# A change to a kernel

A Trainium2 kernel in Tile for eight cores. Each change is traced through the code before it is run; then its result is given, and at the end why.

## The inputs

From the reference program:

~~~python
kernel_name = 'mk_seq_postln_d1_jaxref_r8_f053d9'
~~~

The reference program's inputs, by name, type and shape, before any split over the cores:

~~~text
L0_attn_q: bfloat16 [4, 512, 128]
L0_attn_Wq: bfloat16 [128, 128]
L0_attn_Wk: bfloat16 [128, 128]
L0_attn_Wv: bfloat16 [128, 128]
L0_attn_Wo: bfloat16 [128, 128]
L0_attn_bo: bfloat16 [128]
L0_ffn_Wqkv: bfloat16 [6, 128, 3072]
L0_ffn_q_scale: bfloat16 [6, 64]
L0_ffn_k_scale: bfloat16 [6, 64]
L0_ffn_Wo: bfloat16 [6, 1024, 128]
L0_ffn_ln_g: bfloat16 [6, 128]
L0_ffn_ln_b: bfloat16 [6, 128]
L0_ffn_W1: bfloat16 [6, 128, 682]
L0_ffn_b1: bfloat16 [6, 682]
L0_ffn_W2: bfloat16 [6, 341, 128]
L0_ffn_b2: bfloat16 [6, 128]
~~~

## The kernel

This version passes the check below.

~~~python
import math
import numpy as np
from concourse import bass, mybir
AF = mybir.ActivationFunctionType
ALU = mybir.AluOpType
AX = mybir.AxisListType
F32 = mybir.dt.float32
BF16 = mybir.dt.bfloat16
PSUM = bass.MemoryType.PSUM
NL = 6
DI = 341
def input_shard_spec():
    return {}
def _slopes():
    start = 2.0 ** (-(2.0 ** (-(math.log2(16) - 3))))
    return [start * start**i for i in range(16)]
def _rotary(n, centre):
    half = np.arange(0, 64, 2, dtype=np.float64)
    inv = 1.0 / 10000.0 ** (half / 64)
    t = np.arange(n, dtype=np.float64) - centre
    fr = np.concatenate([inv, inv])[:, None] * t[None, :]
    base = (half + 0.4 * 64) / (1.4 * 64)
    base = np.concatenate([base, base])
    sc = base[:, None] ** (t[None, :] / 16.0)
    return np.cos(fr), np.sin(fr), sc
def slow_consts(nc):
    c, s, sc = _rotary(512, 256)
    p = np.zeros((64, 64), np.float32)
    for d in range(32):
        p[d + 32, d] = -1.0
        p[d, d + 32] = 1.0
    rel = np.abs(np.arange(512)[:, None] - np.arange(512)[None, :]).astype(np.float32)
    i = np.arange(512)[:, None]
    j = np.arange(512)[None, :]
    msk = np.where((j <= i) & (i - j <= 32), 0.0, 1.0).astype(np.float32)
    arr = {
        "s_rot": np.stack([c * sc, s * sc, c / sc, s / sc], 1).astype(np.float32),
        "s_perm": p,
        "s_rel": rel,
        "s_msk": msk,
        "s_id": np.eye(128, dtype=np.float32),
    }
    return {k: nc.inline_tensor(v, name=k) for k, v in arr.items()}
def slow_path(tc, ins, out):
    nc = tc.nc
    cd = slow_consts(nc)
    slopes = _slopes()
    with (
        tc.tile_pool(name="z_c", bufs=1) as cp,
        tc.tile_pool(name="z_w", bufs=1) as wp,
        tc.tile_pool(name="z_t", bufs=1) as sp,
        tc.tile_pool(name="z_p", bufs=1, space=PSUM) as pp,
    ):
        ldc = nc.sync.dma_start
        rot = cp.tile([64, 4, 512], F32, name="z_rot")
        ldc(out=rot[:], in_=cd["s_rot"][:, :, :])
        perm = cp.tile([64, 64], F32, name="z_perm")
        ldc(out=perm[:], in_=cd["s_perm"][:, :])
        rel = cp.tile([128, 4, 512], F32, name="z_rel")
        ldc(out=rel[:], in_=cd["s_rel"][:, :].rearrange("(a p) j -> p a j", p=128))
        msk = cp.tile([128, 4, 512], F32, name="z_msk")
        ldc(out=msk[:], in_=cd["s_msk"][:, :].rearrange("(a p) j -> p a j", p=128))
        idf = cp.tile([128, 128], F32, name="z_idf")
        ldc(out=idf[:], in_=cd["s_id"][:, :])
        idb = cp.tile([128, 128], BF16, name="z_idb")
        nc.vector.tensor_copy(idb[:], idf[:])
        avg = cp.tile([128, 128], F32, name="z_avg")
        nc.vector.memset(avg[:], 1.0 / 128)
        ones = cp.tile([64, 64], F32, name="z_one")
        nc.vector.memset(ones[:], 1.0)
        eps = cp.tile([128, 1], F32, name="z_eps")
        nc.vector.memset(eps[:], 1e-5)
        lnb = cp.tile([128, 1], F32, name="z_lnb")
        nc.vector.memset(lnb[:], 0.5 * 20 * math.log(2.0))
        x = cp.tile([128, 512], F32, name="z_x")
        x1 = cp.tile([128, 512], F32, name="z_x1")
        xb = cp.tile([128, 512], BF16, name="z_xb")
        xs = cp.tile([128, 512], F32, name="z_xs")
        att = cp.tile([128, 4, 1024], BF16, name="z_att")
        att_t = cp.tile([128, 8, 512], BF16, name="z_attT")
        v = cp.tile([128, 4, 1024], BF16, name="z_v")
        def psum(i, shape=(128, 512), dt=F32):
            return pp.tile(list(shape), dt, name="z_ps%d" % i)
        def layer_norm(src, dst, g=None, b=None):
            mu = psum(0)
            nc.tensor.matmul(mu[:], avg[:], src[:], start=True, stop=True)
            d = sp.tile([128, 512], F32, name="z_d")
            nc.vector.tensor_tensor(d[:], src[:], mu[:], op=ALU.subtract)
            sq = sp.tile([128, 512], F32, name="z_sq")
            nc.vector.tensor_tensor(sq[:], d[:], d[:], op=ALU.mult)
            var = psum(1)
            nc.tensor.matmul(var[:], avg[:], sq[:], start=True, stop=True)
            r = sp.tile([128, 512], F32, name="z_r")
            nc.scalar.activation(r[:], var[:], AF.Ln, bias=eps[:])
            nc.scalar.activation(r[:], r[:], AF.Exp, scale=-0.5)
            if g is None:
                nc.vector.tensor_tensor(dst[:], d[:], r[:], op=ALU.mult)
            else:
                nc.vector.tensor_tensor(d[:], d[:], r[:], op=ALU.mult)
                nc.vector.tensor_scalar(dst[:], d[:], g, b, op0=ALU.mult, op1=ALU.add)
        def attention(qt, kt, h, dh, tab, coef):
            for a in range(4):
                s_ps = psum(2)
                nc.tensor.matmul(s_ps[:], qt[:, a * 128 : (a + 1) * 128], kt[:], start=True, stop=True)
                s = sp.tile([128, 512], F32, name="z_s")
                nc.vector.scalar_tensor_tensor(s[:], tab[:, a, :], coef, s_ps[:], op0=ALU.mult, op1=ALU.add)
                m = sp.tile([128, 1], F32, name="z_m")
                nc.vector.reduce_max(m[:], s[:], axis=AX.X, negate=True)
                p = sp.tile([128, 512], BF16, name="z_pr")
                l = sp.tile([128, 1], F32, name="z_l")
                nc.scalar.activation(p[:], s[:], AF.Exp, bias=m[:], accum_out=l[:])
                pt_ps = psum(3, (128, 4, 128), BF16)
                for c in range(4):
                    nc.tensor.transpose(pt_ps[:, c, :], p[:, c * 128 : (c + 1) * 128], idb[:])
                pt = sp.tile([128, 4, 128], BF16, name="z_pt")
                nc.vector.tensor_copy(pt[:], pt_ps[:])
                o = psum(4, (128, 64))
                for c in range(4):
                    nc.tensor.matmul(
                        o[:, :dh], pt[:, c, :], v[:, c, h * dh : (h + 1) * dh], start=c == 0, stop=c == 3
                    )
                rl = sp.tile([128, 1], F32, name="z_rl")
                nc.vector.reciprocal(rl[:], l[:])
                nc.vector.tensor_scalar(att[:, a, h * dh : (h + 1) * dh], o[:, :dh], rl[:], None, op0=ALU.mult)
        def project_out(w, nch):
            for c in range(nch):
                for a in range(4):
                    t = psum(5, (128, 128), BF16)
                    nc.tensor.transpose(t[:], att[:, a, c * 128 : (c + 1) * 128], idb[:])
                    nc.vector.tensor_copy(att_t[:, c, a * 128 : (a + 1) * 128], t[:])
            y = psum(6)
            for c in range(nch):
                nc.tensor.matmul(y[:], w[:, c, :], att_t[:, c, :], start=c == 0, stop=c == nch - 1)
            return y
        def shifted(src, dst):
            nc.vector.tensor_copy(dst[0:64, :], src[0:64, :])
            nc.vector.tensor_copy(dst[64:128, 1:512], src[64:128, 0:511])
            nc.vector.memset(dst[64:128, 0:1], 0.0)
        with tc.For_i(0, 4, 1) as b:
            xin = wp.tile([128, 4, 128], BF16, name="z_xin")
            nc.sync.dma_start(
                out=xin[:],
                in_=ins["L0_attn_q"][bass.ds(b, 1), :, :].rearrange("o (a p) c -> p (o a) c", p=128),
            )
            for a in range(4):
                t = psum(5, (128, 128), BF16)
                nc.tensor.transpose(t[:], xin[:, a, :], idb[:])
                nc.vector.tensor_copy(x[:, a * 128 : (a + 1) * 128], t[:])
            nc.vector.tensor_copy(xb[:], x[:])
            w4 = []
            for n in ("Wq", "Wk", "Wv", "Wo"):
                wl = wp.tile([128, 1, 128], BF16, name="z_l0" + n)
                nc.sync.dma_start(out=wl[:, 0, :], in_=ins["L0_attn_" + n][:, :])
                t = psum(5, (128, 128), BF16)
                nc.tensor.transpose(t[:], wl[:, 0, :], idb[:])
                wt = wp.tile([128, 1, 128], BF16, name="z_l0t" + n)
                nc.vector.tensor_copy(wt[:, 0, :], t[:])
                w4.append(wt)
            bo = wp.tile([128, 1], BF16, name="z_bo")
            nc.sync.dma_start(out=bo[:], in_=ins["L0_attn_bo"][:].rearrange("(p o) -> p o", o=1))
            bof = wp.tile([128, 1], F32, name="z_bof")
            nc.vector.tensor_copy(bof[:], bo[:])
            for a in range(4):
                vp = psum(1)
                nc.tensor.matmul(vp[:, :128], xb[:, a * 128 : (a + 1) * 128], w4[2][:, 0, :], start=True, stop=True)
                nc.vector.tensor_copy(v[:, a, :128], vp[:, :128])
            for h in range(16):
                qk = []
                for n in range(2):
                    ps = psum(n)
                    nc.tensor.matmul(ps[:8, :], w4[n][:, 0, h * 8 : h * 8 + 8], xb[:], start=True, stop=True)
                    t = sp.tile([8, 512], BF16, name="z_q%d" % n)
                    nc.vector.tensor_scalar(t[:], ps[:8, :], 1.0 if n else 8**-0.5, None, op0=ALU.mult)
                    qk.append(t)
                attention(qk[0], qk[1], h, 8, rel, -slopes[h])
            y = project_out(w4[3], 1)
            nc.vector.scalar_tensor_tensor(x1[:], y[:], bof[:], x[:], op0=ALU.add, op1=ALU.add)
            layer_norm(x1, x)
            nc.vector.tensor_copy(x1[:], x[:])
            with tc.For_i(0, NL, 1) as i:
                lw = lambda n: ins["L0_ffn_" + n]
                wqkv = wp.tile([128, 3072], BF16, name="z_wqkv")
                nc.sync.dma_start(out=wqkv[:], in_=lw("Wqkv")[bass.ds(i, 1), :, :].rearrange("o p c -> p (o c)"))
                wo = wp.tile([128, 8, 128], BF16, name="z_wo")
                nc.sync.dma_start(
                    out=wo[:], in_=lw("Wo")[bass.ds(i, 1), :, :].rearrange("o (a p) c -> p (o a) c", p=128)
                )
                w1 = wp.tile([128, 2 * DI], BF16, name="z_w1")
                nc.sync.dma_start(out=w1[:], in_=lw("W1")[bass.ds(i, 1), :, :].rearrange("o p c -> p (o c)"))
                w2 = wp.tile([128, 3, 128], BF16, name="z_w2")
                cs = ((0, 128), (128, 128), (256, 85))
                for c, (o, n) in enumerate(cs):
                    nc.sync.dma_start(
                        out=w2[:n, c, :], in_=lw("W2")[bass.ds(i, 1), o : o + n, :].rearrange("o p c -> p (o c)")
                    )
                vb = wp.tile([128, 16], BF16, name="z_vb")
                nc.vector.memset(vb[:], 0.0)
                def col(k, name, o, n):
                    nc.sync.dma_start(
                        out=vb[:n, k : k + 1], in_=lw(name)[bass.ds(i, 1), o : o + n].rearrange("o p -> p o")
                    )
                col(0, "ln_g", 0, 128)
                col(1, "ln_b", 0, 128)
                col(2, "b2", 0, 128)
                col(3, "q_scale", 0, 64)
                col(4, "k_scale", 0, 64)
                for c, (o, n) in enumerate(cs):
                    col(5 + c, "b1", o, n)
                    col(8 + c, "b1", DI + o, n)
                vf = wp.tile([128, 16], F32, name="z_vf")
                nc.vector.tensor_copy(vf[:], vb[:])
                shifted(x, xb)
                for a in range(4):
                    for hh in range(2):
                        vp = psum(1)
                        nc.tensor.matmul(
                            vp[:],
                            xb[:, a * 128 : (a + 1) * 128],
                            wqkv[:, 2048 + hh * 512 : 2560 + hh * 512],
                            start=True,
                            stop=True,
                        )
                        nc.vector.tensor_copy(v[:, a, hh * 512 : hh * 512 + 512], vp[:])
                for h in range(16):
                    qk = []
                    for n in range(2):
                        ps = psum(0)
                        o = n * 1024 + h * 64
                        nc.tensor.matmul(ps[:64, :], wqkv[:, o : o + 64], xb[:], start=True, stop=True)
                        qr = sp.tile([64, 512], F32, name="z_qr")
                        nc.scalar.activation(qr[:], ps[:64, :], AF.Copy)
                        sq = sp.tile([64, 512], F32, name="z_q2")
                        nc.vector.tensor_tensor(sq[:], qr[:], qr[:], op=ALU.mult)
                        ss = psum(1)
                        nc.tensor.matmul(ss[:64, :], ones[:], sq[:], start=True, stop=True)
                        r = sp.tile([64, 512], F32, name="z_qn")
                        nc.vector.tensor_scalar(r[:], ss[:64, :], 1e-24, None, op0=ALU.max)
                        nc.scalar.activation(r[:], r[:], AF.Ln, scale=2.0**20)
                        nc.scalar.activation(r[:], r[:], AF.Exp, scale=-0.5, bias=lnb[:64, :])
                        nc.vector.scalar_tensor_tensor(
                            qr[:], qr[:], vf[:64, 3 + n : 4 + n], r[:], op0=ALU.mult, op1=ALU.mult
                        )
                        pr = psum(7)
                        nc.tensor.matmul(pr[:64, :], perm[:], qr[:], start=True, stop=True)
                        t1 = sp.tile([64, 512], F32, name="z_t1")
                        nc.vector.tensor_tensor(t1[:], pr[:64, :], rot[:, 2 * n + 1, :], op=ALU.mult)
                        nc.vector.tensor_tensor(qr[:], qr[:], rot[:, 2 * n, :], op=ALU.mult)
                        t = sp.tile([64, 512], F32, name="z_qq%d" % n)
                        nc.vector.scalar_tensor_tensor(
                            t[:], qr[:], 1.0, t1[:], op0=ALU.mult, op1=ALU.add
                        )
                        if n == 0:
                            nc.vector.tensor_scalar(t[:], t[:], 8.0, None, op0=ALU.mult)
                        qk.append(t)
                    attention(qk[0], qk[1], h, 64, msk, -1e30)
                y = project_out(wo, 8)
                nc.vector.tensor_tensor(x[:], y[:], x[:], op=ALU.add)
                shifted(x, xs)
                layer_norm(xs, xb, vf[:, 0:1], vf[:, 1:2])
                hs = []
                for c, (o, n) in enumerate(cs):
                    g_ps = psum(0)
                    nc.tensor.matmul(g_ps[:n, :], w1[:, DI + o : DI + o + n], xb[:], start=True, stop=True)
                    g = sp.tile([128, 512], F32, name="z_g")
                    nc.scalar.activation(g[:n, :], g_ps[:n, :], AF.Gelu, bias=vf[:n, 8 + c : 9 + c])
                    a_ps = psum(1)
                    nc.tensor.matmul(a_ps[:n, :], w1[:, o : o + n], xb[:], start=True, stop=True)
                    hm = sp.tile([128, 512], BF16, name="z_h%d" % c)
                    nc.vector.scalar_tensor_tensor(
                        hm[:n, :], a_ps[:n, :], vf[:n, 5 + c : 6 + c], g[:n, :], op0=ALU.add, op1=ALU.mult
                    )
                    hs.append(hm)
                y2 = psum(6)
                for c, (o, n) in enumerate(cs):
                    nc.tensor.matmul(y2[:], w2[:n, c, :], hs[c][:n, :], start=c == 0, stop=c == 2)
                nc.vector.scalar_tensor_tensor(x[:], y2[:], vf[:, 2:3], x[:], op0=ALU.add, op1=ALU.add)
            nc.vector.tensor_tensor(x[:], x[:], x1[:], op=ALU.add)
            layer_norm(x, xb)
            res = sp.tile([128, 4, 128], BF16, name="z_res")
            for a in range(4):
                t = psum(5, (128, 128), BF16)
                nc.tensor.transpose(t[:], xb[:, a * 128 : (a + 1) * 128], idb[:])
                nc.vector.tensor_copy(res[:, a, :], t[:])
            nc.sync.dma_start(
                out=out[bass.ds(b, 1), :, :].rearrange("o (a p) c -> p (o a) c", p=128), in_=res[:]
            )
def kernel(tc, ins, outs):
    slow_path(tc, ins, outs[0])
~~~

## The check

Each version is built for the chip and then run in the instruction-level simulator with its race detector on. The run must end, and the outputs must be finite and agree with the reference within bounds. A version can fail by a data race, a semaphore race, a deadlock, NaN or inf, wrong values, a read of memory that it has not written, or a refusal by the build. The simulator fills memory that was never written with NaN and refuses most reads of bytes that still belong to an earlier tile. Tile gives a tile its slot at its first write; tiles of one tag take their slots in the order in which the code first writes them, while other ready work may be reordered; a deadlock over slots is found when the kernel is built. The race detector takes semaphore waits and drains, with what follows from them, as order. Queue order serves between TensorE's matmuls and transposes, except in the row-tile case below; on another engine it does not order a compute instruction's write after an earlier compute instruction's read, whatever the distance. It also counts as data races, when nothing orders them, two engines on one PSUM bank and 32-partition quadrant, reads included; two matmuls from different row tiles of one tiling mode into one bank and quadrant; and two Pool instructions in which different Q7 cores both read or both write the same 16 partitions, the cores being counted from each operand's start partition. A wait on an engine's compute instruction covers its earlier compute instructions. Most reads of SBUF or PSUM bytes last written under another tensor's name are refused, padding included.

## Change 1, to the kernel above

~~~diff
--- before.py
+++ after.py
@@ -1,4 +1,5 @@
 import math
+import ml_dtypes
 import numpy as np
 from concourse import bass, mybir
 AF = mybir.ActivationFunctionType
@@ -6,6 +7,7 @@
 AX = mybir.AxisListType
 F32 = mybir.dt.float32
 BF16 = mybir.dt.bfloat16
+BF = ml_dtypes.bfloat16
 PSUM = bass.MemoryType.PSUM
 NL = 6
 DI = 341
@@ -284,5 +286,593 @@
             nc.sync.dma_start(
                 out=out[bass.ds(b, 1), :, :].rearrange("o (a p) c -> p (o a) c", p=128), in_=res[:]
             )
+def _slope8(h):
+    return 2.0 ** (-0.5 * (h - 2))
+def _hi_lo(v):
+    hi = np.asarray(v, np.float64).astype(BF).astype(np.float64)
+    return hi, (np.asarray(v, np.float64) - hi).astype(BF).astype(np.float64)
+def fast_consts():
+    i = np.arange(128)
+    iden = np.eye(128)
+    cm = np.eye(128) - 1.0 / 128
+    avg = np.full((128, 128), 1.0 / 128)
+    diag = np.concatenate([np.eye(128) * 2.0 ** (1 - m) for m in range(9)], 1)
+    t1 = -2.0 * np.maximum(i[:, None] - i[None, :], 0)
+    t2 = -2.0 * np.maximum(i[None, :] - i[:, None], 0)
+    tt = []
+    for t in (t1, t2):
+        hi, lo = _hi_lo(t * math.sqrt(2.0))
+        tt += [t, hi, lo]
+    qtab = np.zeros((128, 4, 256))
+    ktab = np.zeros((2, 128, 4, 512))
+    pos = np.arange(256)
+    for h in range(16):
+        hg, g = divmod(h, 4)
+        hi, lo = _hi_lo(_slope8(h))
+        r = 32 * g + 8
+        for n, v in enumerate((pos, pos, hi, lo, hi, lo)):
+            qtab[r + n, hg, :] = v
+        for half in range(2):
+            sg = 1.0 if half == 0 else -1.0
+            al = np.concatenate([np.full(128, -1.0), np.full(128, 1.0), np.full(256, sg)])
+            be = -al * np.concatenate([pos, pos])
+            ga = np.concatenate([np.zeros(256), np.full(256, -256.0)])
+            for n, v in enumerate((al * hi, al * lo, be, be, ga, ga)):
+                ktab[half, r + n, hg, :] = v
+    blk = np.zeros((128, 2, 32))
+    selr = np.zeros((128, 2, 128))
+    for q in range(2):
+        for par in range(2):
+            blk[64 * par : 64 * par + 64, q, 2 * q + par] = 1.0
+            for g in range(4):
+                selr[32 * g + 2 * q + par, q, 64 * par : 64 * par + 64] = 1.0
+    oneh = np.ones((128, 2, 32))
+    oneh[:, 0, 1] = 0.0
+    oneh[:, 1, :] = 0.0
+    oneh[:, 1, 1] = 1.0
+    perm = np.zeros((128, 128))
+    for par in range(2):
+        for d in range(32):
+            perm[64 * par + d + 32, 64 * par + d] = -1.0
+            perm[64 * par + d, 64 * par + d + 32] = 1.0
+    c, s, sc = _rotary(290, 145)
+    rot = np.stack([np.concatenate([a, a], 0) for a in (c * sc, s * sc, c / sc, s / sc)], 1)
+    msk = np.zeros((2, 128, 2, 86))
+    j = np.arange(128)[:, None]
+    q = np.arange(86)[None, :]
+    bad = (j < q) | (j > q + 32) | (j >= 118)
+    msk[:, :, :, :] = np.where(bad, -1e30, 0.0)[None, :, None, :]
+    msk[0, :, 0, :] = np.where(bad | ((j < 34) & (q >= 2)), -1e30, 0.0)
+    flat = lambda a: np.asarray(a).reshape(128, -1)
+    early = np.concatenate([flat(a) for a in (iden, cm, avg, qtab, diag, np.stack(tt, 1))], 1).astype(BF)
+    late = np.concatenate([flat(a) for a in (perm, blk, selr, oneh, rot)], 1).astype(BF)
+    half = np.concatenate([ktab.reshape(2, 128, -1), msk.reshape(2, 128, -1)], 2).astype(BF)
+    flag = np.stack([np.zeros((128, 1)), np.ones((128, 1))]).astype(np.float32)
+    return early, late, half, flag
+CH = ((0, 128), (128, 128), (256, 85))
+SET_LN_EXP = "natural_log_exp_and_others"
 def kernel(tc, ins, outs):
-    slow_path(tc, ins, outs[0])
+    nc = tc.nc
+    out = outs[0]
+    with tc.tile_pool(name="keep", bufs=1) as keep:
+        flag = fast_path(tc, ins, out, keep)
+        bad = nc.values_load(flag[0:1, 0:1], min_val=0, max_val=1 << 20)
+    with tc.If(bad > 0):
+        slow_path(tc, ins, out)
+def fast_path(tc, ins, out, keep):
+    nc = tc.nc
+    V, A, P, T = nc.vector, nc.scalar, nc.gpsimd, nc.tensor
+    early_np, late_np, half_np, flag_np = fast_consts()
+    early_d = nc.inline_tensor(early_np, name="c_early")
+    late_d = nc.inline_tensor(late_np, name="c_late")
+    half_d = nc.inline_tensor(half_np, name="c_half")
+    flag_d = nc.inline_tensor(flag_np, name="c_flag")
+    flag = keep.tile([1, 1], mybir.dt.int32, name="badflag")
+    with (
+        tc.tile_pool(name="c", bufs=1) as cp,
+        tc.tile_pool(name="w", bufs=1) as wp,
+        tc.tile_pool(name="t", bufs=2) as sp,
+        tc.tile_pool(name="b", bufs=1) as bp,
+        tc.tile_pool(name="u", bufs=6) as up,
+        tc.tile_pool(name="r", bufs=4) as rp_,
+        tc.tile_pool(name="psw", bufs=3, space=PSUM) as pw,
+        tc.tile_pool(name="psn", bufs=2, space=PSUM) as pn,
+    ):
+        pid = nc.sync.partition_id()
+        half = pid % 2
+        bat = pid // 2
+        pid_v = nc.vector.partition_id()
+        slot = (pid_v // 2) * 2
+        xt = cp.tile([128, 4, 128], BF16, name="xt")
+        q_in = ins["L0_attn_q"]
+        nc.sync.dma_start(
+            out=xt[:, 0:2, :], in_=q_in[bass.ds(bat, 1), bass.ds(half * 256, 256), :].rearrange("o (a p) c -> p (o a) c", p=128)
+        )
+        nc.sync.dma_start(
+            out=xt[:, 2:4, :], in_=q_in[bass.ds(bat, 1), bass.ds(256 - half * 256, 256), :].rearrange("o (a p) c -> p (o a) c", p=128)
+        )
+        wst = cp.tile([128, 4, 128], BF16, name="wst")
+        for n, k in enumerate(("Wq", "Wk", "Wv", "Wo")):
+            nc.scalar.dma_start(out=wst[:, n, :], in_=ins["L0_attn_" + k][:, :])
+        early = cp.tile([128, early_np.shape[1]], BF16, name="early")
+        nc.scalar.dma_start(out=early[:, 0:384], in_=early_d[:, 0:384])
+        nc.scalar.dma_start(out=early[:, 384:], in_=early_d[:, 384:])
+        hc = cp.tile([128, half_np.shape[2]], BF16, name="hc")
+        nc.sync.dma_start(out=hc[:], in_=half_d[bass.ds(half, 1), :, :].rearrange("o p c -> p (o c)"))
+        fl = cp.tile([128, 1], F32, name="fl")
+        nc.sync.dma_start(out=fl[:], in_=flag_d[bass.ds(half, 1), :, :].rearrange("o p c -> p (o c)"))
+        late = cp.tile([128, late_np.shape[1]], BF16, name="late")
+        nc.sync.dma_start(out=late[:], in_=late_d[:, :])
+        vst = cp.tile([67, 128], BF16, name="vst")
+        P.memset(vst[:], 0.0)
+        f = lambda n: ins["L0_ffn_" + n]
+        nc.sync.dma_start(out=vst[0:6, :], in_=f("ln_g")[:, :])
+        nc.sync.dma_start(out=vst[6:12, :], in_=f("ln_b")[:, :])
+        nc.sync.dma_start(out=vst[12:18, :], in_=f("b2")[:, :])
+        for d in range(2):
+            nc.sync.dma_start(out=vst[18:24, 64 * d : 64 * d + 64], in_=f("q_scale")[:, :])
+            nc.sync.dma_start(out=vst[24:30, 64 * d : 64 * d + 64], in_=f("k_scale")[:, :])
+        for s in range(2):
+            for c, (o, n) in enumerate(CH):
+                r = 30 + 6 * (3 * s + c)
+                nc.sync.dma_start(out=vst[r : r + 6, 0:n], in_=f("b1")[:, s * DI + o : s * DI + o + n])
+        nc.sync.dma_start(out=vst[66:67, :], in_=ins["L0_attn_bo"][:].rearrange("(o c) -> o c", o=1))
+        wqkv, wo, w1, w2 = [], [], [], []
+        for l in range(NL):
+            a = wp.tile([128, 3072], BF16, name="wqkv%d" % l)
+            nc.sync.dma_start(out=a[:], in_=f("Wqkv")[l])
+            b = wp.tile([128, 8, 128], BF16, name="wo%d" % l)
+            nc.sync.dma_start(out=b[:], in_=f("Wo")[l].rearrange("(a p) c -> p a c", p=128))
+            c = wp.tile([128, 2 * DI], BF16, name="w1%d" % l)
+            nc.sync.dma_start(out=c[:], in_=f("W1")[l])
+            d = wp.tile([128, 3, 128], BF16, name="w2%d" % l)
+            nc.sync.dma_start(out=d[:, 0:2, :], in_=f("W2")[l, 0:256, :].rearrange("(a p) c -> p a c", p=128))
+            nc.sync.dma_start(out=d[0:85, 2, :], in_=f("W2")[l, 256:341, :])
+            wqkv.append(a)
+            wo.append(b)
+            w1.append(c)
+            w2.append(d)
+        e = 0
+        def take(t, n, shape=None):
+            nonlocal e
+            v = t[:, e : e + n]
+            e += n
+            return v if shape is None else v.rearrange("p (a b) -> p a b", a=shape)
+        iden, cm, avg = take(early, 128), take(early, 128), take(early, 128)
+        qtab = take(early, 1024, 4)
+        diag = take(early, 9 * 128, 9)
+        ttab = take(early, 6 * 128, 6)
+        e = 0
+        perm = take(late, 128)
+        blk = take(late, 64, 2)
+        selr = take(late, 256, 2)
+        oneh = take(late, 64, 2)
+        rot = take(late, 4 * 290, 4)
+        e = 0
+        ktab = take(hc, 2048, 4)
+        mask = take(hc, 172, 2)
+        eps = cp.tile([128, 1], F32, name="eps")
+        V.memset(eps[:], 1e-5)
+        lnb_k = cp.tile([128, 1], F32, name="lnb_k")
+        V.memset(lnb_k[:], 10 * math.log(2.0))
+        lnb_q = cp.tile([128, 1], F32, name="lnb_q")
+        V.memset(lnb_q[:], 13 * math.log(2.0))
+        smax = cp.tile([128, 258], F32, name="smax")
+        P.memset(smax[:], 0.0)
+        smin = cp.tile([128, 258], F32, name="smin")
+        P.memset(smin[:], 0.0)
+        every = [cp.tile([128, 8, 34], BF16, name="every%d" % l) for l in range(NL)]
+        gath = cp.tile([128, 8, 258], BF16, name="gath")
+        def wide(name="wide"):
+            return pw.tile([128, 2, 512], F32, name="wide")
+        def narrow():
+            return pn.tile([128, 512], F32, name="narrow")
+        last_act = [None]
+        def ln_exp_table():
+            ins_ = A.preload_act_table_set(SET_LN_EXP)
+            return ins_
+        def copy(eng, o, i):
+            if eng is A:
+                A.activation(o, i, AF.Copy)
+            else:
+                eng.tensor_copy(o, i)
+        def track(src, n):
+            P.tensor_tensor(smax[:, :n], smax[:, :n], src, op=ALU.add)
+            low = sp.tile([128, 258], F32, name="low")
+            P.tensor_scalar(low[:, :n], src, 2.0**-60, None, op0=ALU.is_lt)
+            P.tensor_tensor(smin[:, :n], smin[:, :n], low[:, :n], op=ALU.add)
+        def plain_ln(src, dst):
+            xb_ = sp.tile([128, 256], BF16, name="ln_xb")
+            V.tensor_copy(xb_[:], src)
+            mu = narrow()
+            T.matmul(mu[:, :256], avg, xb_[:], start=True, stop=True)
+            d = sp.tile([128, 256], F32, name="ln_d")
+            V.tensor_tensor(d[:], src, mu[:, :256], op=ALU.subtract)
+            sq = sp.tile([128, 256], BF16, name="ln_sq")
+            V.tensor_tensor(sq[:], d[:], d[:], op=ALU.mult)
+            var = narrow()
+            T.matmul(var[:, :256], avg, sq[:], start=True, stop=True)
+            r = sp.tile([128, 256], F32, name="ln_r")
+            A.activation(r[:], var[:, :256], AF.Ln, bias=eps[:])
+            A.activation(r[:], r[:], AF.Exp, scale=-0.5)
+            V.tensor_tensor(dst, d[:], r[:], op=ALU.mult)
+        with tc.collective(
+            replica_groups=[list(range(8))], shared_outs=[t[:] for t in every] + [gath[:]], sems=NL + 1
+        ) as cc:
+            ln_exp_table()
+            tp = narrow()
+            tpb = tp[:].bitcast(BF16)
+            for a in range(4):
+                T.transpose(tpb[:, a * 128 : a * 128 + 128], xt[:, a, :], iden)
+            xb = cp.tile([128, 512], BF16, name="xb")
+            V.tensor_copy(xb[:], tpb[:, 0:512])
+            x0 = cp.tile([128, 256], F32, name="x0")
+            A.activation(x0[:], tpb[:, 0:256], AF.Copy)
+            tw = narrow()
+            twb = tw[:].bitcast(BF16)
+            for a in range(4):
+                T.transpose(twb[:, a * 128 : a * 128 + 128], wst[:, a, :], iden)
+            wpad = cp.tile([128, 2, 4, 4, 32], BF16, name="wpad")
+            P.memset(wpad[:], 0.0)
+            for n in range(2):
+                V.tensor_copy(
+                    wpad[:, n, :, :, 0:8],
+                    twb[:, n * 128 : n * 128 + 128].rearrange("p (a g d) -> p a g d", a=4, g=4),
+                )
+            wvo = cp.tile([128, 2, 128], BF16, name="wvo")
+            V.tensor_copy(wvo[:], twb[:, 256:512].rearrange("p (a c) -> p a c", a=2))
+            tv = narrow()
+            tvb = tv[:].bitcast(BF16)
+            T.transpose(tvb[:, 0:67], vst[:, :], iden[0:67, 0:67])
+            vec = cp.tile([128, 67], F32, name="vec")
+            A.activation(vec[:], tvb[:, 0:67], AF.Copy)
+            def wp_of(n, hg):
+                return wpad[:, n, hg, :, :].rearrange("p g d -> p (g d)")
+            q0 = cp.tile([128, 4, 256], BF16, name="q0")
+            for m in range(2):
+                w = wide()
+                for s in range(2):
+                    T.matmul(w[:, s, :256], wp_of(0, 2 * m + s), xb[:, 0:256], start=True, stop=True)
+                V.tensor_tensor(
+                    q0[:, 2 * m : 2 * m + 2, :], w[:, :, :256], qtab[:, 2 * m : 2 * m + 2, :], op=ALU.add
+                )
+            k0 = cp.tile([128, 4, 512], BF16, name="k0")
+            for m in range(2):
+                w = wide()
+                for s in range(2):
+                    T.matmul(w[:, s, :], wp_of(1, 2 * m + s), xb[:], start=True, stop=True)
+                V.tensor_tensor(k0[:, 2 * m : 2 * m + 2, :], w[:], ktab[:, 2 * m : 2 * m + 2, :], op=ALU.add)
+            v0 = cp.tile([128, 4, 16, 9], BF16, name="v0")
+            P.memset(v0[:, :, :, 8:9], 1.0)
+            vp = narrow()
+            for a in range(4):
+                T.matmul(
+                    vp[:, a * 128 : a * 128 + 128], xb[:, a * 128 : a * 128 + 128], wvo[:, 0, :], start=True, stop=True
+                )
+            V.tensor_copy(v0[:, :, :, 0:8], vp[:].rearrange("p (a h d) -> p a h d", a=4, h=16))
+            o0 = pn.tile([128, 2, 16, 16], F32, name="narrow")
+            isq = 8**-0.5
+            for hg in range(4):
+                for gp in range(2):
+                    p0 = sp.tile([128, 2, 4, 256], BF16, name="p0")
+                    for kp in range(2):
+                        w = wide()
+                        wv = w[:].rearrange("p s (t q) -> p s t q", t=2)
+                        for t in range(2):
+                            kt = 2 * kp + t
+                            for s in range(2):
+                                r = 32 * (2 * gp + s)
+                                T.matmul(
+                                    wv[:, s, t, :],
+                                    k0[r : r + 32, hg, kt * 128 : kt * 128 + 128],
+                                    q0[r : r + 32, hg, :],
+                                    start=True,
+                                    stop=True,
+                                    tile_position=(r, 0),
+                                )
+                            if kp == 0:
+                                for s in range(2):
+                                    h = 4 * hg + 2 * gp + s
+                                    if h % 2 == 0:
+                                        m, tabs = (h - 2) // 2, (3 * t,)
+                                    else:
+                                        m, tabs = (h - 1) // 2, (3 * t + 1, 3 * t + 2)
+                                    for n, tb in enumerate(tabs):
+                                        T.matmul(
+                                            wv[:, s, t, t * 128 : t * 128 + 128],
+                                            diag[:, m + 1, :],
+                                            ttab[:, tb, :],
+                                            start=False,
+                                            stop=True,
+                                            skip_group_check=True,
+                                        )
+                        A.activation(
+                            p0[:, :, 2 * kp : 2 * kp + 2, :].rearrange("p s t q -> p s (t q)"), w[:], AF.Exp, scale=isq
+                        )
+                    for s in range(2):
+                        h = 4 * hg + 2 * gp + s
+                        for qt in range(2):
+                            for kt in range(4):
+                                T.matmul(
+                                    o0[:, qt, h, 0:9],
+                                    p0[:, s, kt, qt * 128 : qt * 128 + 128],
+                                    v0[:, kt, h, :],
+                                    start=kt == 0,
+                                    stop=kt == 3,
+                                    skip_group_check=True,
+                                )
+            sum0 = sp.tile([128, 2, 16], F32, name="sum0")
+            V.tensor_copy(sum0[:], o0[:, :, :, 8])
+            track(sum0[:].rearrange("p a h -> p (a h)"), 32)
+            rec0 = sp.tile([128, 2, 16], F32, name="rec0")
+            V.reciprocal(rec0[:], sum0[:])
+            a0 = sp.tile([128, 2, 16, 8], BF16, name="a0")
+            V.tensor_tensor(
+                a0[:], o0[:, :, :, 0:8], rec0[:].unsqueeze(3).broadcast_to([128, 2, 16, 8]), op=ALU.mult
+            )
+            ta = narrow()
+            tab = ta[:].bitcast(BF16)
+            for a in range(2):
+                T.transpose(tab[:, a * 128 : a * 128 + 128], a0[:, a, :, :].rearrange("p h d -> p (h d)"), iden)
+            at = sp.tile([128, 256], BF16, name="at")
+            V.tensor_copy(at[:], tab[:, 0:256])
+            y0 = narrow()
+            T.matmul(y0[:, :256], wvo[:, 1, :], at[:], start=True, stop=True)
+            xp = sp.tile([128, 256], F32, name="xp")
+            V.scalar_tensor_tensor(xp[:], y0[:, :256], vec[:, 66:67], x0[:], op0=ALU.add, op1=ALU.add)
+            x1 = cp.tile([128, 256], F32, name="x1")
+            plain_ln(xp[:], x1[:])
+            X = sp.tile([128, 258], F32, name="X")
+            V.tensor_copy(X[:, 2:258], x1[:])
+            for l in range(NL):
+                snd = sp.tile([128, 34], BF16, name="snd")
+                V.tensor_copy(snd[:], X[:, 224:258])
+                cc.remote_dma_broadcast_einops(every[l][:], snd[:], remote_sem=cc.sems[l], repeat="R p f -> S p R f")
+                cc.wait_inc(cc.sems[l], 16, acquire=[every[l][:]])
+                xs = sp.tile([128, 300], BF16, name="xs")
+                P.memset(xs[:, 290:300], 0.0)
+                P.memset(xs[64:128, 0:1], 0.0)
+                V.tensor_copy(xs[0:64, 34:290], X[0:64, 2:258])
+                V.tensor_copy(xs[64:128, 35:290], X[64:128, 2:257])
+                hal = sp.tile([128, 34], F32, name="hal")
+                V.tensor_scalar(
+                    hal[:], every[l][:, bass.ds(slot, 1), :].rearrange("p o f -> p (o f)"), fl[:], None, op0=ALU.mult
+                )
+                V.tensor_copy(xs[0:64, 0:34], hal[0:64, :])
+                V.tensor_copy(xs[64:128, 1:35], hal[64:128, :])
+                V.tensor_copy(X[:, 0:2], hal[:, 32:34])
+                dd = []
+                for n in range(2):
+                    d = sp.tile([128, 2, 128], BF16, name="dd%d" % n)
+                    V.tensor_scalar(
+                        d[:, 0, :], iden, vec[:, 18 + 6 * n + l : 19 + 6 * n + l], None, op0=ALU.mult
+                    )
+                    V.tensor_scalar(
+                        d[:, 1, :], perm, vec[:, 18 + 6 * n + l : 19 + 6 * n + l], None, op0=ALU.mult
+                    )
+                    dd.append(d)
+                qk = []
+                for n, (c0, nt) in enumerate(((32, 258), (0, 290))):
+                    us, sqs = [], []
+                    fin = bp.tile([128, 8, nt + 10 * n], BF16, name="fin%d" % n)
+                    if n:
+                        P.memset(fin[:, :, 290:300], 0.0)
+                    rc = rot[:, 2 * n, c0 : c0 + nt].unsqueeze(1).broadcast_to([128, 2, nt])
+                    rs = rot[:, 2 * n + 1, c0 : c0 + nt].unsqueeze(1).broadcast_to([128, 2, nt])
+                    for m in range(4):
+                        w = wide()
+                        for s in range(2):
+                            p = 2 * m + s
+                            T.matmul(
+                                w[:, s, :nt],
+                                wqkv[l][:, n * 1024 + p * 128 : n * 1024 + p * 128 + 128],
+                                xs[:, c0 : c0 + nt],
+                                start=True,
+                                stop=True,
+                            )
+                        raw = rp_.tile([128, 2, nt], BF16, name="raw")
+                        sqr = rp_.tile([128, 2, nt], BF16, name="sqr")
+                        u1 = up.tile([128, 2, nt], BF16, name="u1")
+                        u2 = up.tile([128, 2, nt], BF16, name="u2")
+                        A.activation(raw[:], w[:, :, :nt], AF.Copy)
+                        P.tensor_tensor(sqr[:], raw[:], raw[:], op=ALU.mult)
+                        V.tensor_tensor(u1[:], raw[:], rc, op=ALU.mult)
+                        V.tensor_tensor(u2[:], raw[:], rs, op=ALU.mult)
+                        us.append((u1, u2))
+                        sqs.append(sqr)
+                    ss = narrow()
+                    for p in range(8):
+                        g = 32 * (p % 4)
+                        T.matmul(
+                            ss[g : g + 32, :nt],
+                            blk[:, p // 4, :],
+                            sqs[p // 2][:, p % 2, :],
+                            start=p < 4,
+                            stop=p >= 4,
+                            skip_group_check=True,
+                        )
+                    rl = sp.tile([128, nt], F32, name="rl%d" % n)
+                    V.tensor_scalar(rl[:], ss[:, :nt], 1e-24, None, op0=ALU.max)
+                    A.activation(rl[:], rl[:], AF.Ln, scale=2.0**20)
+                    rb = sp.tile([128, nt], BF16, name="rb%d" % n)
+                    A.activation(rb[:], rl[:], AF.Exp, scale=-0.5, bias=(lnb_k if n else lnb_q)[:])
+                    for m in range(4):
+                        sl = slice(2 * m, 2 * m + 2)
+                        w = wide()
+                        for s in range(2):
+                            p = 2 * m + s
+                            g = 32 * (p % 4)
+                            T.matmul(
+                                w[:, s, :nt],
+                                selr[g : g + 32, p // 4, :],
+                                rb[g : g + 32, :],
+                                start=True,
+                                stop=True,
+                                tile_position=(g, 0),
+                            )
+                        rsb = sp.tile([128, 2, nt], BF16, name="rsb%d" % n)
+                        A.activation(rsb[:], w[:, :, :nt], AF.Copy)
+                        w = wide()
+                        for s in range(2):
+                            p = 2 * m + s
+                            T.matmul(w[:, s, :nt], dd[n][:, 0, :], us[m][0][:, s, :], start=True, stop=False)
+                            T.matmul(w[:, s, :nt], dd[n][:, 1, :], us[m][1][:, s, :], start=False, stop=True)
+                        V.tensor_tensor(fin[:, sl, :nt], w[:, :, :nt], rsb[:], op=ALU.mult)
+                    qk.append(fin)
+                qf, kf = qk
+                vt = bp.tile([128, 3, 1024], BF16, name="vt")
+                for g in range(3):
+                    w = wide()
+                    for s in range(2):
+                        T.matmul(
+                            w[:, s, :],
+                            xs[:, 86 * g : 86 * g + 128],
+                            wqkv[l][:, 2048 + s * 512 : 2560 + s * 512],
+                            start=True,
+                            stop=True,
+                        )
+                    copy(V if g == 1 else A, vt[:, g, :].rearrange("p (s c) -> p s c", s=2), w[:])
+                on = bp.tile([128, 8, 258], BF16, name="on")
+                for ph in range(2):
+                    pt = sp.tile([128, 3, 2, 4, 86], BF16, name="pt")
+                    for g in range(3):
+                        w = wide()
+                        mk = mask[:, 0 if g == 0 else 1, :].unsqueeze(1).broadcast_to([128, 4, 86])
+                        for par in range(2):
+                            T.matmul(
+                                w[:, par, :344].rearrange("p (a q) -> p a q", a=4),
+                                iden,
+                                mk,
+                                start=True,
+                                stop=True,
+                                skip_group_check=True,
+                            )
+                        for pp in range(4):
+                            for par in range(2):
+                                r = 64 * par
+                                T.matmul(
+                                    w[:, par, pp * 86 : pp * 86 + 86],
+                                    kf[r : r + 64, 4 * ph + pp, 86 * g : 86 * g + 128],
+                                    qf[r : r + 64, 4 * ph + pp, 86 * g : 86 * g + 86],
+                                    start=False,
+                                    stop=True,
+                                    skip_group_check=True,
+                                    tile_position=(r, 0),
+                                )
+                        A.activation(pt[:, g, :, :, :].rearrange("p a b q -> p a (b q)"), w[:, :, :344], AF.Exp)
+                    sm = narrow()
+                    for g in range(3):
+                        for par in range(2):
+                            for pp in range(4):
+                                T.matmul(
+                                    sm[32 * pp : 32 * pp + 32, 86 * g : 86 * g + 86],
+                                    oneh[:, par, :],
+                                    pt[:, g, par, pp, :],
+                                    start=par == 0,
+                                    stop=par == 1,
+                                    skip_group_check=True,
+                                )
+                    smf = sp.tile([128, 258], F32, name="smf")
+                    V.tensor_copy(smf[:], sm[:, :258])
+                    track(smf[:], 258)
+                    lr = sp.tile([128, 258], F32, name="lr")
+                    A.activation(lr[:], smf[:], AF.Ln)
+                    rb = sp.tile([128, 258], BF16, name="rbo")
+                    A.activation(rb[:], lr[:], AF.Exp, scale=-1.0)
+                    for pp in range(4):
+                        p = 4 * ph + pp
+                        o = narrow()
+                        for g in range(3):
+                            for par in range(2):
+                                r = 64 * par
+                                T.matmul(
+                                    o[r : r + 64, 86 * g : 86 * g + 86],
+                                    vt[:, g, p * 128 + r : p * 128 + r + 64],
+                                    pt[:, g, par, pp, :],
+                                    start=True,
+                                    stop=True,
+                                    skip_group_check=True,
+                                )
+                        ob = sp.tile([128, 258], BF16, name="ob")
+                        A.activation(ob[:], o[:, :258], AF.Copy)
+                        rp = narrow()
+                        T.matmul(
+                            rp[:, :258],
+                            selr[32 * pp : 32 * pp + 32, 0, :],
+                            rb[32 * pp : 32 * pp + 32, :],
+                            start=True,
+                            stop=True,
+                            tile_position=(32 * pp, 0),
+                        )
+                        V.tensor_tensor(on[:, p, :], ob[:], rp[:, :258], op=ALU.mult)
+                y = narrow()
+                for p in range(8):
+                    T.matmul(y[:, :258], wo[l][:, p, :], on[:, p, :], start=p == 0, stop=p == 7)
+                Y = sp.tile([128, 258], F32, name="Y")
+                V.tensor_tensor(Y[:], y[:, :258], X[:], op=ALU.add)
+                ys = sp.tile([128, 256], BF16, name="ys")
+                V.tensor_copy(ys[0:64, :], Y[0:64, 2:258])
+                V.tensor_copy(ys[64:128, :], Y[64:128, 1:257])
+                dps = narrow()
+                T.matmul(dps[:, :256], cm, ys[:], start=True, stop=True)
+                sq = sp.tile([128, 256], BF16, name="ln_sq")
+                A.activation(sq[:], dps[:, :256], AF.Square)
+                var = narrow()
+                T.matmul(var[:, :256], avg, sq[:], start=True, stop=True)
+                r = sp.tile([128, 256], F32, name="ln_r")
+                A.activation(r[:], var[:, :256], AF.Ln, bias=eps[:])
+                A.activation(r[:], r[:], AF.Exp, scale=-0.5)
+                xn = sp.tile([128, 256], BF16, name="xn")
+                V.tensor_tensor(xn[:], dps[:, :256], r[:], op=ALU.mult)
+                xg = sp.tile([128, 256], BF16, name="xg")
+                V.tensor_scalar(xg[:], xn[:], vec[:, l : l + 1], vec[:, 6 + l : 7 + l], op0=ALU.mult, op1=ALU.add)
+                hs = sp.tile([128, 3, 256], BF16, name="hs")
+                for c, (o, n) in enumerate(CH):
+                    w = wide()
+                    T.matmul(w[:n, 0, :256], w1[l][:, DI + o : DI + o + n], xg[:], start=True, stop=True)
+                    T.matmul(w[:n, 1, :256], w1[l][:, o : o + n], xg[:], start=True, stop=True)
+                    gl = sp.tile([128, 256], BF16, name="gl")
+                    k = 30 + 6 * (3 + c) + l
+                    last = A.activation(gl[:n, :], w[:n, 0, :256], AF.Gelu, bias=vec[:n, k : k + 1])
+                    k = 30 + 6 * c + l
+                    V.scalar_tensor_tensor(
+                        hs[:n, c, :], w[:n, 1, :256], vec[:n, k : k + 1], gl[:n, :], op0=ALU.add, op1=ALU.mult
+                    )
+                with tc.issue_after(last.ins):
+                    ln_exp_table()
+                y2 = narrow()
+                for c, (o, n) in enumerate(CH):
+                    T.matmul(y2[:, :256], w2[l][:n, c, :], hs[:n, c, :], start=c == 0, stop=c == 2)
+                X = sp.tile([128, 258], F32, name="X")
+                V.scalar_tensor_tensor(
+                    X[:, 2:258], y2[:, :256], vec[:, 12 + l : 13 + l], Y[:, 2:258], op0=ALU.add, op1=ALU.add
+                )
+            xf = sp.tile([128, 256], F32, name="xf")
+            V.tensor_tensor(xf[:], X[:, 2:258], x1[:], op=ALU.add)
+            fin = sp.tile([128, 256], BF16, name="finb")
+            plain_ln(xf[:], fin[:])
+            mine = sp.tile([128, 258], BF16, name="mine")
+            bad = sp.tile([128, 4], F32, name="bad")
+            V.tensor_reduce(bad[:, 0:1], smax[:], axis=AX.X, op=ALU.max)
+            V.tensor_reduce(bad[:, 1:2], smin[:], axis=AX.X, op=ALU.max)
+            V.tensor_scalar(bad[:, 2:3], bad[:, 0:1], 2.0**60, None, op0=ALU.is_gt)
+            V.tensor_scalar(bad[:, 3:4], bad[:, 1:2], 0.5, None, op0=ALU.is_gt)
+            V.tensor_copy(mine[:, 256:258], bad[:, 2:4])
+            tf = narrow()
+            tfb = tf[:].bitcast(BF16)
+            for a in range(2):
+                T.transpose(tfb[:, a * 128 : a * 128 + 128], fin[:, a::2], iden)
+            V.tensor_copy(mine[:, 0:256], tfb[:, 0:256])
+            cc.remote_dma_broadcast_einops(gath[:], mine[:], remote_sem=cc.sems[NL], repeat="R p f -> S p R f")
+            cc.wait_inc(cc.sems[NL], 16, acquire=[gath[:]])
+        ov = out[:, :, :].rearrange("b (h p t) c -> p (b h) (t c)", h=2, p=128)
+        nc.sync.dma_start(out=ov[:, 0:4, :], in_=gath[:, 0:4, 0:256])
+        nc.scalar.dma_start(out=ov[:, 4:8, :], in_=gath[:, 4:8, 0:256])
+        fb = sp.tile([128, 1], F32, name="fb")
+        V.tensor_reduce(fb[:], gath[:, :, 256:258], axis=AX.XY, op=ALU.add)
+        fbb = sp.tile([128, 1], BF16, name="fbb")
+        V.tensor_copy(fbb[:], fb[:])
+        fp = narrow()
+        T.matmul(fp[0:1, 0:1], fbb[:], oneh[:, 0, 0:1], start=True, stop=True)
+        V.tensor_copy(flag[:], fp[0:1, 0:1])
+    return flag
~~~

### Trace

1. The hunks in order.
 - Imports: `ml_dtypes` and `BF` are added.
 - New constants: `_slope8`, `_hi_lo` and `fast_consts` build the early, late, half and flag tables.
 - `kernel` now runs `fast_path`, loads `flag`, and enters `slow_path` under `tc.If(bad > 0)`.
 - `fast_path` adds pools `c`, `w`, `t`, `b`, `u`, `r`, `psw` and `psn`, and one collective with 7 semaphores and buffers `every0..5` and `gath`.
 - Inside it come one ALiBi attention, six windowed layers, a final norm, a broadcast and the output DMAs.

2. Space. `wide` holds 2 banks x 3 slots = 6, and `narrow` holds 1 x 2 = 2, so 8 banks are used; `o0` is 2·16·16·4 = 2048 bytes, one bank. The weights take 6·(6144+2048+1364+768) = 61,944 bytes. Tables are about 14 KiB, u1/u2 take 6·2·1160 = 13,920, and the `b` pool about 19 KiB. The total is far below 208 KiB. The slow path's pools open after the fast ones close.

3. Do the ALiBi tables give the right bias? `_slopes()` gives 2^(-0.5(h+1)), and times sqrt 8 that is `_slope8(h)`. For key tile 0, al = -1 gives -(q-k), and `t1 = -2 max(k-q,0)` mends q<k. Tile 1 uses al = +1 and `t2`. For half 0 the other keys get q-pk-256, and for half 1 -(q-pk)-256. At h=0, m=-1 selects diag 0; at h=15, m=7 selects diag 8 with the sqrt 2 tables. The values agree.

4. Do flags clear another group? In bank s, t=0 runs its `start=True` matmul and its diag additions before t=1's `start=True`, on the same tile and engine in order. `o0` finishes kt 0..3 for one (qt,h) before the next start. `sm` starts each quadrant at par 0, adds at par 1, then moves to another g. `ss` starts quadrants 0..3 at p<4 and adds at p 4..7. The mask matmul opens 344 columns and the scores add. Each is complete before its bits are cleared again, by the Trainium skill's page on PSUM.

5. Do two row tiles share a bank? Scores use r=32(2gp+s) into bank s, windowed scores use r=64·par into bank par, and `selr` uses g into bank s. Each bank sees one row tile per slot use, and slot reuse waits for the ACT or Vector reader. Reads of `tpb` by Vector and ACT, and of `dps` by both, fall on one tile, which Tile serializes by bank.

6. Window geometry. xs column 32+q is query q, with keys q..q+32. Group 2 reads columns 172..299; 290:300 are zeroed in both `xs` and `fin1`. For half 0 the halo is multiplied by `fl` = 0, and queries 0 and 1 keep columns 0..33 open, so their sums are 33 and not zero. Query 2 reaches key 34. `Y[64:128, 1:257]` needs position -1, whose y and X are 0 in half 0. For half 1, column 1 uses keys 1..33, with the shifted halo in `xs[64:128, 1:35]`. `slot` is the even core of the pair. No unwritten byte is read here.

7. Slots. u1 and u2 have 6 slots; n=0 takes 4, n=1 takes 2 and then reuses slots released by the dd matmuls of n=0, which come earlier in the code. `sqr` has 4, freed after `ss`. `narrow` has 2: `o0` lives through the head loop with only `wide` beside it, then `ta` and `y0` alternate. No cycle of waits appears.

8. Remote traffic. Each layer has its own `every[l]` and `cc.sems[l]`, so no broadcast overwrites a buffer in use, and no count is shared between layers. The final `gath` has its own semaphore; the output index R = 2b+h and token h·256+2p+t match `fin[:, a::2]`.

9. Pool instructions per layer. The code has `P.memset(xs[:, 290:300], 0.0)` and then `P.memset(xs[64:128, 0:1], 0.0)`. Which cores serve them? The check counts cores from each operand's start partition. The first starts at 0: cores 4..7 write partitions 64..127. The second starts at 64: cores 0..3 write partitions 64..127. Both write the same 16-partition groups with different cores.

10. Does anything wait between the two? They write disjoint columns, 290..299 and 0, of one tile, so there is no byte overlap for a dependency. Neither has an input. The slot's release, if any, is met by the first write and concerns earlier readers, not the first memset. The Trainium skill's GPSIMD page states that consecutive Pool instructions are no barrier between cores: a core begins its next instruction when its own share is done. In layer 0 core 0 may finish partitions 0..15 of the first memset and begin writing partition 64 while core 4 still writes it. Nothing printed orders them.

11. Does the same hold elsewhere? In layers 1..5 the last `track` of the previous layer writes `smin` over 128 partitions from start 0, and the start-64 memset follows it on Pool without using its output. The `sqr` of n=1 is covered, since it waits on ACT, which waits on matmuls reading `xs` from column 0. The other Pool operands start at 0, and their cores agree with one another.

12. Numerics. The q scale is 2^13·2^-10 = 8, and `rot` repeats at d and d+32, so permuting after the product is equal. Sums are guarded by `smax` and `smin`. No value fault shows.

13. Forecast. Arithmetic, PSUM use, slots and semaphores close. The pair of memsets on `xs`, met in layer 0 on every schedule that keeps them adjacent, is what the check names a data race. Remaining doubt rests on whether the builder inserts a wait that the lines do not show.

Verdict before the run: it fails with a data race (chance of passing: 40 in 100).

### Result

The version passed the check.

## Why change 1 passed

A near version was refused by the build:

~~~text
ValueError: Not enough space for pool "t" with 170.9375 kb per partition, max_allocated=0 in MemoryType.SB. There was 108.5625 kb per partition left
Pool allocated at kernel.py:408
~~~

From that version to this one (the hunks that bear on the fault; 3 others are left out):

~~~diff
--- before.py
+++ after.py
@@ -373,4 +373,7 @@
         tc.tile_pool(name="w", bufs=1) as wp,
         tc.tile_pool(name="t", bufs=2) as sp,
+        tc.tile_pool(name="b", bufs=1) as bp,
+        tc.tile_pool(name="u", bufs=6) as up,
+        tc.tile_pool(name="r", bufs=4) as rp_,
         tc.tile_pool(name="psw", bufs=3, space=PSUM) as pw,
         tc.tile_pool(name="psn", bufs=2, space=PSUM) as pn,
@@ -651,9 +654,6 @@
                 qk = []
                 for n, (c0, nt) in enumerate(((32, 258), (0, 290))):
-                    raw = sp.tile([128, 8, nt], BF16, name="raw%d" % n)
-                    sqr = sp.tile([128, 8, nt], BF16, name="sqr%d" % n)
-                    u1 = sp.tile([128, 8, nt], BF16, name="u1%d" % n)
-                    u2 = sp.tile([128, 8, nt], BF16, name="u2%d" % n)
-                    fin = sp.tile([128, 8, nt + 10 * n], BF16, name="fin%d" % n)
+                    us, sqs = [], []
+                    fin = bp.tile([128, 8, nt + 10 * n], BF16, name="fin%d" % n)
                     if n:
                         P.memset(fin[:, :, 290:300], 0.0)
@@ -671,9 +671,14 @@
                                 stop=True,
                             )
-                        sl = slice(2 * m, 2 * m + 2)
-                        A.activation(raw[:, sl, :], w[:, :, :nt], AF.Copy)
-                        P.tensor_tensor(sqr[:, sl, :], raw[:, sl, :], raw[:, sl, :], op=ALU.mult)
-                        V.tensor_tensor(u1[:, sl, :], raw[:, sl, :], rc, op=ALU.mult)
-                        V.tensor_tensor(u2[:, sl, :], raw[:, sl, :], rs, op=ALU.mult)
+                        raw = rp_.tile([128, 2, nt], BF16, name="raw")
+                        sqr = rp_.tile([128, 2, nt], BF16, name="sqr")
+                        u1 = up.tile([128, 2, nt], BF16, name="u1")
+                        u2 = up.tile([128, 2, nt], BF16, name="u2")
+                        A.activation(raw[:], w[:, :, :nt], AF.Copy)
+                        P.tensor_tensor(sqr[:], raw[:], raw[:], op=ALU.mult)
+                        V.tensor_tensor(u1[:], raw[:], rc, op=ALU.mult)
+                        V.tensor_tensor(u2[:], raw[:], rs, op=ALU.mult)
+                        us.append((u1, u2))
+                        sqs.append(sqr)
                     ss = narrow()
                     for p in range(8):
@@ -682,5 +687,5 @@
                             ss[g : g + 32, :nt],
                             blk[:, p // 4, :],
-                            sqr[:, p, :],
+                            sqs[p // 2][:, p % 2, :],
                             start=p < 4,
                             stop=p >= 4,
@@ -711,10 +716,10 @@
                         for s in range(2):
                             p = 2 * m + s
-                            T.matmul(w[:, s, :nt], dd[n][:, 0, :], u1[:, p, :], start=True, stop=False)
-                            T.matmul(w[:, s, :nt], dd[n][:, 1, :], u2[:, p, :], start=False, stop=True)
+                            T.matmul(w[:, s, :nt], dd[n][:, 0, :], us[m][0][:, s, :], start=True, stop=False)
+                            T.matmul(w[:, s, :nt], dd[n][:, 1, :], us[m][1][:, s, :], start=False, stop=True)
                         V.tensor_tensor(fin[:, sl, :nt], w[:, :, :nt], rsb[:], op=ALU.mult)
                     qk.append(fin)
                 qf, kf = qk
-                vt = sp.tile([128, 3, 1024], BF16, name="vt")
+                vt = bp.tile([128, 3, 1024], BF16, name="vt")
                 for g in range(3):
                     w = wide()
@@ -728,5 +733,5 @@
                         )
                     copy(V if g == 1 else A, vt[:, g, :].rearrange("p (s c) -> p s c", s=2), w[:])
-                on = sp.tile([128, 8, 258], BF16, name="on")
+                on = bp.tile([128, 8, 258], BF16, name="on")
                 for ph in range(2):
                     pt = sp.tile([128, 3, 2, 4, 86], BF16, name="pt")
~~~

The tightest place is SBUF space. The near version's pool `t` needed 170.9375 KiB, with 108.5625 KiB left. The raw, sqr, u1, u2, fin, vt and on tiles took 54,272 bytes of it; at `bufs=2` that is 106 KiB, so the other tags keep 64.9375 KiB.

This version puts `fin`, `vt` and `on` in `bufs=1` (18.75 KiB). `raw`, `sqr`, `u1` and `u2` become two-block tiles of at most 1,160 bytes. Padded to 32 bytes, `u` takes about 13.9 KiB and `r` about 9.25 KiB. The four pools need about 106.8 KiB, so the margin is under 2 KiB. The lines that hold it are `tc.tile_pool(name="b", bufs=1)` and the smaller `raw`, `sqr`, `u1` and `u2`.

Six slots of `u1` and `u2` suffice: four are live in one pass, and the earlier readers come first.

The two Pool memsets of `xs` do put different cores on partitions 64..127. The deciding rule is from the check: such a pair must be ordered. The kernel writes no semaphore between its local instructions (only the collective's, in `cc.sems`); Tile generates those, so it likely orders this pair. No printed line shows that wait.

On a chip. No chip run of this version is shown, and a pass in the simulator leaves that open.

The trace in hindsight. Steps 10, 11 and 13 went wrong; step 11 carried the inference of step 10 over to the last `track` and the start-64 memset of layers 1..5. Step 10 said "Nothing printed orders them". The cores of step 9 are counted rightly, and the GPSIMD page's warning is real, but an absent printed wait was taken for an absent wait. This kernel writes none for its local dependencies, since Tile makes them, and disjoint bytes were assumed to leave Tile nothing to order. The pass shows the detector found the pair ordered or did not count it; the printed lines do not say which.

Step 2 was also false: "The total is far below 208 KiB" was never summed, left out pools `t` and `r` and most of `c`, and the true margin is under 2 KiB. Adding them, with the `t` tags at two buffers, would have shown it. Step 5's "one row tile per slot use" ignores the full-row `diag` and mask matmuls in the same banks; they are another tiling mode, so the check's rule on row tiles of one mode does not apply.

To carry over. When large tiles move between pools, sum every tag with its buffer count and padding. In a Tile kernel, do not infer an unordered Pool pair only because no semaphore is written in the code.
